# Building the expert token list in two column ranges, with the routing scratch re-laid under the gather slots and the weight-residue steps rescheduled

A Trainium2 kernel in raw Bass, reviewed for correctness before it was run.

## The reference

~~~python
import numpy as np
import jax
import jax.numpy as jnp
def _softmax(x, axis=-1):
    return jax.nn.softmax(x, axis=axis)
def _gelu(x):
    return jax.nn.gelu(x, approximate=True)
def _silu(x):
    return jax.nn.silu(x)
def _sigmoid(x):
    return jax.nn.sigmoid(x)
def _layernorm(x, axis=-1, eps=1e-05):
    m = jnp.mean(x, axis=axis, keepdims=True)
    v = jnp.var(x, axis=axis, keepdims=True)
    return (x - m) / jnp.sqrt(v + eps)
def _scatter_add(tgt, idx, src, axis=0):
    return tgt.at[idx].add(src)
def _segment_sum(src, seg, n):
    return jax.ops.segment_sum(src, seg, n)
kernel_name = 'mk_prb_d1_jaxref_r8_7a434a'
def setup_inputs(seed: int=0):
    np.random.seed(seed)
    _w = jnp.asarray
    def _L0_attn_setup():
        import jax, jax.numpy as jnp
        import numpy as np
        B, N, D = (8, 128, 512)
        H = 8
        HEAD_DIM = D // H
        E = HEAD_DIM // H
        key = jax.random.key(seed)
        ks = jax.random.split(key, 7)
        s = 0.02
        return {'x': jax.random.normal(ks[0], (B, N, D), dtype=jnp.float32), 'Wqk_w': jax.random.normal(ks[1], (2 * HEAD_DIM, D), dtype=jnp.float32) * s, 'Wqk_b': jnp.zeros((2 * HEAD_DIM,), dtype=jnp.float32), 'Wv_w': jax.random.normal(ks[2], (HEAD_DIM, D), dtype=jnp.float32) * s, 'Wv_b': jnp.zeros((HEAD_DIM,), dtype=jnp.float32), 'Wo_w': jax.random.normal(ks[3], (D, HEAD_DIM), dtype=jnp.float32) * s, 'Wo_b': jnp.zeros((D,), dtype=jnp.float32)}
    _L0_attn_in = _L0_attn_setup()
    def _L0_ffn_setup():
        import jax, jax.numpy as jnp
        import numpy as np
        TOP_K = 2
        key = jax.random.key(seed)
        k0, k1, k2 = jax.random.split(key, 3)
        B, S, D, H, E = (4, 256, 512, 512, 8)
        sc = 1.0 / np.sqrt(D).astype(np.float32)
        x = jax.random.normal(k0, (B, S, D), dtype=jnp.float32)
        W_gate = jax.random.normal(k1, (D, E), dtype=jnp.float32) * sc
        b_gate = jnp.zeros((E,), dtype=jnp.float32)
        W_e = jax.random.normal(k2, (E, D, H), dtype=jnp.float32) * sc
        b_e = jnp.zeros((E, H), dtype=jnp.float32)
        return {'x': x, 'W_gate': W_gate, 'b_gate': b_gate, 'W_e': W_e, 'b_e': b_e}
    _L0_ffn_in = _L0_ffn_setup()
    _d = {'L0_attn_x': _L0_attn_in['x'], 'L0_attn_Wqk_w': _L0_attn_in['Wqk_w'], 'L0_attn_Wqk_b': _L0_attn_in['Wqk_b'], 'L0_attn_Wv_w': _L0_attn_in['Wv_w'], 'L0_attn_Wv_b': _L0_attn_in['Wv_b'], 'L0_attn_Wo_w': _L0_attn_in['Wo_w'], 'L0_attn_Wo_b': _L0_attn_in['Wo_b'], 'L0_ffn_W_gate': _L0_ffn_in['W_gate'], 'L0_ffn_b_gate': _L0_ffn_in['b_gate'], 'L0_ffn_W_e': _L0_ffn_in['W_e'], 'L0_ffn_b_e': _L0_ffn_in['b_e']}
    _x0 = _d['L0_attn_x']
    _d['L0_attn_x'] = jax.random.normal(jax.random.fold_in(jax.random.key(seed), 1), (4, 512, 512), dtype=_x0.dtype)
    del _x0
    return _d
def reference(L0_attn_x, L0_attn_Wqk_w, L0_attn_Wqk_b, L0_attn_Wv_w, L0_attn_Wv_b, L0_attn_Wo_w, L0_attn_Wo_b, L0_ffn_W_gate, L0_ffn_b_gate, L0_ffn_W_e, L0_ffn_b_e):
    def _L0_attn_ref(x, Wqk_w, Wqk_b, Wv_w, Wv_b, Wo_w, Wo_b):
        import jax, jax.numpy as jnp
        import numpy as np
        B, N, D = (8, 128, 512)
        H = 8
        HEAD_DIM = D // H
        E = HEAD_DIM // H
        b, n, _ = x.shape
        qk = (x @ Wqk_w.T + Wqk_b).reshape(b, n, H, E, 2)
        q = jnp.transpose(qk[..., 0], (0, 2, 1, 3))
        k = jnp.transpose(qk[..., 1], (0, 2, 1, 3))
        v = (x @ Wv_w.T + Wv_b).reshape(b, n, H, E)
        v = jnp.transpose(v, (0, 2, 1, 3))
        scores = jnp.einsum('bhqd,bhkd->bhqk', q, k)
        attn = jax.nn.softmax(scores, axis=-1) / jnp.asarray(HEAD_DIM ** 0.5, x.dtype)
        out = jnp.einsum('bhsl,bhlv->bhsv', attn, v)
        out = jnp.transpose(out, (0, 2, 1, 3)).reshape(b, n, H * E)
        return out @ Wo_w.T + Wo_b
    def _L0_ffn_ref(x, W_gate, b_gate, W_e, b_e):
        import jax, jax.numpy as jnp
        import numpy as np
        TOP_K = 2
        logits = x @ W_gate + b_gate
        _, top_idx = jax.lax.top_k(logits, TOP_K)
        y_all = jax.nn.relu(jnp.einsum('bsd,edh->bseh', x, W_e) + b_e)
        y = jnp.take_along_axis(y_all, top_idx[..., None], axis=2)
        return y.mean(axis=2)
    x = L0_attn_x
    xn = _layernorm(x, axis=-1)
    x = x + _L0_attn_ref(xn, L0_attn_Wqk_w, L0_attn_Wqk_b, L0_attn_Wv_w, L0_attn_Wv_b, L0_attn_Wo_w, L0_attn_Wo_b) + _L0_ffn_ref(xn, L0_ffn_W_gate, L0_ffn_b_gate, L0_ffn_W_e, L0_ffn_b_e)
    return x
_drawn_inputs = setup_inputs
def setup_inputs(seed=0):
    import zlib
    import numpy as np
    out = dict(_drawn_inputs(seed))
    spreads = {'L0_attn_Wqk_b': (0.0, 0.8),
     'L0_attn_Wv_b': (0.0, 0.8),
     'L0_attn_Wo_b': (0.0, 0.1),
     'L0_ffn_b_gate': (0.0, 0.1),
     'L0_ffn_b_e': (0.0, 0.1)}
    factors = {'L0_attn_Wqk_w': 8.0, 'L0_attn_Wv_w': 8.0, 'L0_attn_Wo_w': 8.0}
    for name, (base, spread) in spreads.items():
        noise = np.random.default_rng([zlib.crc32(name.encode()), seed]).standard_normal(out[name].shape)
        drawn = base * np.exp(spread * noise) if base else spread * noise
        out[name] = jnp.asarray(drawn.astype(out[name].dtype))
    for name, factor in factors.items():
        out[name] = (out[name] * factor).astype(out[name].dtype)
    return out
~~~

## The kernel before

This version passed the check below.

Parts that the change does not touch are left out, as marked.

~~~python
from contextlib import ExitStack
import concourse.bass as bass
from concourse import mybir
F32 = mybir.dt.float32
F32R = mybir.dt.float32r
BF16 = mybir.dt.bfloat16
F16 = mybir.dt.float16
I32 = mybir.dt.int32
U32 = mybir.dt.uint32
ALU = mybir.AluOpType
ACT = mybir.ActivationFunctionType
AX = mybir.AxisListType
P = 128
B, N, D = 4, 512, 512
T = B * N
NT = T // P
KC = D // P
H, HE = 8, 8
HD = H * HE
G = 2
HG = H // G
NE, F = 8, 512
QT = N // P
NS = (2 * T + NE * (P - 1)) // P
NSE = NS + NS % 2
NC = 2 * NT
EPS = 1e-5
BY_128 = 1.5 * 2.0 ** 30
VC = HE + 1
V0 = 2 * HD
GC = V0 + H * VC
PW = GC + NE
RI = 6
RW = 5
RING = 3
GROUPS = ((0, 2), (2, 4), (4, 6), (6, 8), (8, 12), (12, 16))
RX = 14
XF = 12
LATE = 4
NW = 2 * LATE
SCALES_AT = {0: 4, 2: 5}
SPLIT_STEP = dict(zip((5, 7, 9, 11, 13, 15), range(NW - 2)))
W_STEP = {0: 0, 1: 1, 3: 2, 5: 3, 7: 4, 9: 5, 11: 6, 12: 7}
LATE_STEP = {13: (LATE,), 14: (LATE + 1,), 15: (LATE + 2, LATE + 3)}
TOPS_AT = {8: (0,), **{i: (2 * i - 17, 2 * i - 16) for i in range(9, NT)}}
AFTER = NE - 1
K_LAY, Q_LAY = (0, 1, 1, 1), (0, 2, 0, 2)
FREE_0, FREE_1 = NT, 2 * NT
SCORES_AT = 5, 21
FIRST_UNIT_AT = NS - 2
assert SCORES_AT[0] + H * QT // 2 <= SCORES_AT[1] and SCORES_AT[1] + H * QT // 2 <= FIRST_UNIT_AT
FIRST_HALF, HALVES = 2, 48
BY_ROWS = [(b, g) for b in range(B - 1) for g in range(G)]
def attention_and_experts(nc, x, wqk, bqk, wv, bv, wo, bo, wg, bg, we, be, out):
    x_rows = x.rearrange("b n d -> (b n) d")
    out_rows = out.rearrange("b n d -> (b n) d")
    xn_dram = nc.dram_tensor("xn_rows", (T, D), F32).ap()
    y_dram = nc.dram_tensor("expert_rows", (NS * P, F), F32).ap()
    ctx = ExitStack()
    with ctx:
        def sb(name, shape, dt, where=ctx):
            return where.enter_context(nc.sbuf_tensor(name, shape, dt))
        def sem(name):
            return ctx.enter_context(nc.semaphore(name))
# ... lines 65 to 77 left out
        slots_i = sb("slots_i", [P, 2, NT], I32)
        gather_i = sb("gather_i", [P, NS], I32)
        expert_i = sb("expert_i", [P, NS], I32)
        row_mid = sb("row_mid", [P, 4, D], F32)
        chosen_era = ExitStack()
        top_v = sb("top_v", [P, NT, 8], F32, chosen_era)
        top_i = sb("top_i", [P, NT, 8], U32, chosen_era)
        stats = sb("stats", [P, 4, 6], F32, chosen_era)
        mv = sb("mv", [P, NT, 2], F32, chosen_era)
        small = sb("small", [P, 8, NT], F32, chosen_era)
        chosen_era.close()
        v_first_0 = sb("v_first_0", [P, HG, 2 * VC], F32)
        v_second_0 = sb("v_second_0", [P, QT, HG, 2 * VC], F32)
        max_cols = sb("max_cols", [P, G, 2, QT, HG], F32)
        sb("chosen_gap", [P, 2 * NT * 8 + 4 * 6 + NT * 2 + 8 * NT - (1 + QT) * HG * 2 * VC - 2 * H * QT], F32)
        row_max = sb("row_max", [P, 2, H, QT], F32)
        rows_era = ExitStack()
        row_in = sb("row_in", [P, RI, D], F32, rows_era)
        rows_era.close()
        rout = ExitStack()
        hot_tile = sb("hot_tile", [P, NC // 2, NSE, 2], F16, rout)
        hot_val = sb("hot_val", [P, NC // 2, NSE, 2], F16, rout)
        slot_p = sb("slot_p", [P, 2, NT, NE], F32, rout)
        pick = sb("pick", [P, 2, NT, NE], F32, rout)
        mask = sb("mask", [P, NT + 1, NE], BF16, rout)
        mask_last = sb("mask_last", [P, 1, NE], BF16, rout)
        tri = sb("tri", [P, NE, NE], F32, rout)
        ecol = sb("ecol", [P, 4, NE], F32, rout)
        te_cmp = sb("te_cmp", [P, NS, NE], F32, rout)
        te_f = sb("te_f", [P, NS], F32, rout)
        slot_q = sb("slot_q", [P, 2, NC], F16, rout)
        rout.close()
        sb("row_in_place", [P, RI, D], F32)
        turned_era = ExitStack()
        t_hi = sb("t_hi", [P, 2, D], F32R, turned_era)
        t_lo = sb("t_lo", [P, 2, D], F32R, turned_era)
        turned_era.close()
        hot_row = sb("hot_row", [P, NC // 2, P, 2], F16)
        sub = ExitStack()
        ramp_i = sb("ramp_i", [P, P], I32, sub)
        ramp_2 = sb("ramp_2", [P, P, 2], F16, sub)
        token_2 = sb("token_2", [P, 2, NT], F16, sub)
        token_i = sb("token_i", [P, 2, NT], I32, sub)
        wp_hi = sb("wp_hi", [P, KC, PW], F32R, sub)
        wp_lo = sb("wp_lo", [P, KC, PW], F32R, sub)
        bias_p = sb("bias_p", [P, PW], F32, sub)
        sub.close()
# ... lines 125 to 153 left out
        ps_l = ctx.enter_context(nc.psum_tensor("ps_l", [P, 4, 512], F32))
        ps_r = ctx.enter_context(nc.psum_tensor("ps_r", [P, RING, 512], F32))
        ps_o = ctx.enter_context(nc.psum_tensor("ps_o", [P, 512], F32))
        ps_y, ps_t = ps_l[:, 0:2, :], ps_l[:, 2:4, :]
        weights_in = sem("weights_in")
        gate_in = sem("gate_in")
# ... lines 160 to 169 left out
        pool_step = sem("pool_step")
        dve_step = sem("dve_step")
        weights_turned = sem("weights_turned")
        weights_split = sem("weights_split")
# ... lines 174 to 193 left out
        experts_known = sem("experts_known")
        hot_ready = sem("hot_ready")
        pairs_ready = sem("pairs_ready")
        values_hot = sem("values_hot")
        tokens_found = sem("tokens_found")
        gather_ready = sem("gather_ready")
        rows_in = [sem(f"rows_in{s}") for s in range(RI)]
        rows_turned = sem("rows_turned")
# ... lines 202 to 241 left out
        def tile_jobs(n):
            return {14: [("max", 0, 0)], 18: [("k", 1, 0), ("k", 1, 1)],
                    20: [("q", 1, 0), ("q", 1, 1)], 22: [("max", 0, 1)], 30: [("max", 1, 0)], 32: [("k", 2, 0), ("k", 2, 1)],
                    34: [("q", 2, 0), ("q", 2, 1)], FIRST_UNIT_AT: [("first", 0, j) for j in range(HG)]}.get(n, [])
        def batch_scores(b, first, count):
            return [("score", b, HG * (a // (HG * QT)) + a % HG, a // HG % QT) for a in range(first, first + count)]
        def tile_scores(n):
# ... lines 249 to 271 left out
        TAIL = ("o", 0), ("o", 1), ("turn", 0), ("out", 0), ("turn", 1), ("out", 1), ("out", 2), ("out", 3)
        LAST = 2 * HG * B - 1
# ... lines 274 to 286 left out
        KEPT = ("k", "q", "max", "turn", "first")
# ... lines 288 to 345 left out
        def lay_out(eng, step, steps, b, which):
# ... lines 347 to 350 left out
            for at in hi_at:
                eng.tensor_copy(heads[:, :, :, at:at + HE].bitcast(F32R), exact).then_inc(step, 1)
            eng.memset(heads[:, :, :, 0:2], first).then_inc(step, 1)
            steps[0] += 3
            eng.wait_ge(step, steps[0])
# ... lines 356 to 359 left out
        def _(sp):
# ... lines 361 to 385 left out
            def load_bias_e(k):
                es = slice(NE // 2 * k, NE // 2 * (k + 1))
                sp.dma_start(bias_e[:, es, :], be[es, :].rearrange("(a e) h -> a e h", a=1).to_broadcast([P, NE // 2, F])).then_inc(bias_e_in[k], 16)
            sp.wait_ge(projected, NT)
            sp.wait_ge(proj_kept, NT)
# ... lines 391 to 401 left out
            MOVES_AT = {15: (0, 0), 23: (0, 1), 31: (1, 0)}
# ... lines 403 to 431 left out
        def _(pool):
# ... lines 433 to 455 left out
            def pool_scales(g):
# ... lines 457 to 460 left out
                link(pool.tensor_tensor(r, d, small[:, 4, ts], ALU.pow))
                link(pool.tensor_tensor(a, r, d, ALU.mult))
                link(pool.tensor_tensor(d, a, r, ALU.mult))
                link(pool.tensor_scalar(a, d, 0.5, -1.5, ALU.mult, ALU.add))
                link(pool.tensor_tensor(s, a, r, ALU.mult))
                pool.tensor_tensor(small[:, 6, ts], mean, s, ALU.mult).then_inc(norm_ready, 1)
                pool.tensor_scalar(small[:, 5, ts], s, -1.0, None, ALU.mult).then_inc(norm_ready, 1)
            def low_half(c):
                e, half = divmod(c, 2)
                pool.wait_ge(w_in[c % RW], 16 * (c // RW + 1))
# ... lines 471 to 474 left out
            for w in (wp_hi, wp_lo):
                pool.memset(v_columns(w[:])[:, :, :, HE].bitcast(F32), 0.0).then_inc(sums_ready, 1)
            pool.memset(bias_row[:, V0:GC].rearrange("p (h e) -> p h e", e=VC)[:, :, HE], float(HD) ** 0.5).then_inc(sums_ready, 1)
            pool.memset(one_row, 1.0).then_inc(sums_ready, 1)
            link(pool.memset(small[:, 4, :], -0.5))
            root(0)
            root(1)
            pool_scales(2)
            pool_scales(3)
            pool.wait_ge(wo_in, 16)
            pool.tensor_copy(weight_buf(2).rearrange("p (c r k) -> p c r k", c=KC, r=2),
                             weight_buf(3)[:, 0:KC * HD].rearrange("p (c k) -> p c k", c=KC).unsqueeze(2).to_broadcast([P, KC, 2, HD])).then_inc(wo_doubled, 1)
            pool.wait_ge(consts_ready, 6)
            pool.tensor_copy(ramp_2[:], ramp[:].unsqueeze(2).to_broadcast([P, P, 2])).then_inc(pairs_ready, 1)
            pool.tensor_copy(token_2[:], token_i[:]).then_inc(pairs_ready, 1)
            for c in range(NW - 2):
                if c in SCALES_AT:
                    pool_scales(SCALES_AT[c])
                low_half(c)
            pool.wait_ge(projected, NT)
            pool.wait_ge(proj_kept, NT)
            pool.wait_ge(ramp_ready, 4)
            link(pool.memset(lay_0[:], 0.0))
            lay_out(pool, pool_step, steps, 0, "k")
            low_half(NW - 2)
            wait_filled(pool, ("k", 0, 1))
            lay_out(pool, pool_step, steps, 0, "q")
            for s in range(4):
                pool.wait_ge(xn_out[s], 16 * NT // 4)
            pool.wait_ge(xn_made, NT)
            pool.wait_ge(gather_ready, 1)
            def gather(n):
                if n >= RI:
                    pool.wait_ge(rows_turned, n - RI + 1)
                pool.indirect_dma_start(row_in[:, n % RI, :], None, xn_dram,
                                        bass.IndirectOffsetOnAxis(ap=gather_i[:, n:n + 1], axis=0)).then_inc(rows_in[n % RI], 16)
            for n in range(RI):
                if n == 3:
                    low_half(NW - 1)
                    pool.wait_ge(experts_known, 1)
                gather(n)
            pool.wait_ge(half_bias, 1)
            def widen(b):
                tiles = slice(QT * b, QT * (b + 1))
                heads = proj[:, tiles, V0:GC].rearrange("p i (g j e) -> p i g j e", g=G, e=VC)
                pool.tensor_copy(first_values(b)[:, :, 0:VC], heads[:, 0, 0]).then_inc(values_wide, 1)
                pool.tensor_copy(second_values(b)[:, :, :, VC:2 * VC], heads[:, :, 1]).then_inc(values_wide, 1)
            for n in range(NS):
                if n == 10:
                    pool.memset(v_first_0[:, :, VC:2 * VC], 0.0).then_inc(values_wide, 1)
                    pool.memset(v_second_0[:, :, :, 0:VC], 0.0).then_inc(values_wide, 1)
                    widen(0)
                pool.wait_ge(y_relu, n + 1)
                pool.tensor_tensor(row_mid[:, n % 4, :], row_mid[:, n % 4, :], bias_o[:], ALU.add).then_inc(y_done, 1)
                if n + RI < NS:
                    gather(n + RI)
# ... lines 531 to 570 left out
        def _(act):
            def row(ap):
                return ap.rearrange("(a d) -> a d", a=1).to_broadcast([P, ap.shape[0]])
            act.dma_start(weight_buf(0), wqk).then_inc(weights_in, 16)
            act.dma_start(weight_buf(1)[0:HD], wv).then_inc(weights_in, 16)
# ... lines 576 to 578 left out
            def one(ap):
                return ap.rearrange("(a d) -> a d", a=1)
            act.dma_start(bias_row[:, 0:2 * HD], one(bqk)).then_inc(biases_in, 16)
            act.dma_start(bias_row[:, V0:GC].rearrange("p (h e) -> p h e", e=VC)[:, :, 0:HE], one(bv).rearrange("a (h e) -> a h e", e=HE)).then_inc(biases_in, 16)
            act.dma_start(bias_row[:, GC:PW], one(bg)).then_inc(biases_in, 16)
            act.dma_start(weight_buf(3)[:, 0:KC * HD], wo.rearrange("(p c) k -> p (c k)", c=KC)).then_inc(wo_in, 16)
            def split_w(c):
                e, half = divmod(c, 2)
                if c < NW:
                    act.wait_ge(w_in[c % RW], 16 * (c // RW + 1))
                else:
# ... lines 590 to 627 left out
            act.wait_ge(pairs_ready, 2)
            act.activation(ramp_ps, ramp[:, 0:NSE], ACT.Copy).then_inc(ramp_ready, 1)
            act.activation(pairs_ps, ramp_2[:].rearrange("p c k -> p (c k)").bitcast(F32), ACT.Copy).then_inc(ramp_ready, 1)
            act.activation(tokens_ps[:, 0:NC // 2], token_2[:].rearrange("p r i -> p (r i)").bitcast(F32), ACT.Copy).then_inc(ramp_ready, 1)
            act.activation(lower_ps, lower[:], ACT.Copy).then_inc(ramp_ready, 1)
            for c in range(NW - 2, NW):
                split_w(c)
            act.wait_ge(bias_o_in, 16)
# ... lines 636 to 702 left out
            for b in range(B):
                for u in range(2 * HG):
                    n = 2 * HG * b + u
                    for half in range(2):
                        if 2 * n + half > 2:
                            exponentials(n, half)
                        if half == 0:
                            for job in unit_jobs(b, u):
                                if job[0] in KEPT:
                                    keep(*job)
                    if (u == 0 and b >= 1) or (b, u) == (B - 1, HG):
                        keep_o(n)
            for part in range(2):
# ... lines 716 to 718 left out
            for part in range(2):
                wait_tail(act, "turn", part)
                act.activation(o_t[:, query_halves[part]], ps_y[:, part, query_halves[part]], ACT.Copy).then_inc(o_kept, 1)
            act.wait_ge(res_out[(NT - 1) % 4], 16 * ((NT - 1) // 4))
            wait_tail(act, "out", QT - 1)
            act.activation(res[:, (NT - 1) % 4, :], tail_bank(QT - 1), ACT.Copy).then_inc(last_made, 1)
        @block.vector
        def _(dve):
            steps = [0]
            def link(ins):
                steps[0] += 1
                ins.then_inc(dve_step, 1)
                dve.wait_ge(dve_step, steps[0])
            def moments(i):
                x_landed(dve, i)
                link(dve.bn_stats(stats[:, i % 4, :], x_buf(i)))
                dve.bn_aggr(mv[:, i, :], stats[:, i % 4, :]).then_inc(dve_step, 1)
                steps[0] += 1
            def variance(g):
                ts = slice(*GROUPS[g])
                dve.wait_ge(dve_step, steps[0])
                dve.tensor_scalar(ps_o[:, ts], mv[:, ts, 1], EPS, None, ALU.add).then_inc(var_ready, 1)
            ENDS = {end - 1 for first, end in GROUPS[2:]}
            def later_moments(i):
                x_landed(dve, i)
                link(dve.bn_stats(stats[:, i % 4, :], x_buf(i)))
                dve.bn_aggr(mv[:, i, :], stats[:, i % 4, :]).then_inc(var_ready if i in ENDS else dve_step, 1)
                steps[0] += i not in ENDS
            def scales(g):
# ... lines 748 to 751 left out
                dve.wait_ge(root_ready, g + 1)
                link(dve.scalar_tensor_tensor(out=a, in0=r, scalar=-0.5, in1=d, op0=ALU.mult, op1=ALU.mult))
                link(dve.scalar_tensor_tensor(out=c, in0=r, scalar=1.0, in1=a, op0=ALU.mult, op1=ALU.mult))
                link(dve.scalar_tensor_tensor(out=s, in0=c, scalar=1.5, in1=r, op0=ALU.add, op1=ALU.mult))
                dve.scalar_tensor_tensor(out=small[:, 6, ts], in0=mean, scalar=-1.0, in1=s,
                                         op0=ALU.mult, op1=ALU.mult).then_inc(norm_ready, 1)
                dve.tensor_copy(small[:, 5, ts], s).then_inc(norm_ready, 1)
            def low(i):
# ... lines 760 to 764 left out
            def keep_proj(i):
                dve.wait_ge(projected, i + 1)
                if i == 0:
                    dve.wait_ge(bias_kept, 1)
                dve.tensor_tensor(proj[:, i, :], ps_y[:, i % 2, 0:PW], bias_p[:], ALU.add).then_inc(proj_kept, 1)
            def top(i):
                dve.wait_ge(proj_kept, i + 1)
                logits = proj[:, i, GC:PW]
                link(dve.max(top_v[:, i, :], logits))
                dve.max_index(top_i[:, i, :], top_v[:, i, :], logits).then_inc(dve_step, 1)
                steps[0] += 1
            moments(0)
# ... lines 777 to 802 left out
            top_f = ps_o[:, 0:2 * NT].rearrange("p (r i) -> p r i", r=2)
            def choose(first, end, chosen):
                ts = slice(first, end)
                dve.wait_ge(dve_step, steps[0])
                link(dve.tensor_copy(top_f[:, :, ts], top_i[:, ts, 0:2].rearrange("p i r -> p r i")))
                link(dve.tensor_tensor(pick[:, :, ts], ramp[:, 0:NE].unsqueeze(1).unsqueeze(1).to_broadcast([P, 2, end - first, NE]),
                                       top_f[:, :, ts].unsqueeze(3).to_broadcast([P, 2, end - first, NE]), ALU.is_equal))
                dve.tensor_reduce(chosen, pick[:, :, ts].rearrange("p r i e -> p i e r"), AX.X, ALU.max).then_inc(mask_ready, 1)
            dve.wait_ge(consts_ready, 6)
# ... lines 812 to 815 left out
            choose(NT - 1, NT, mask_last[:])
            dve.wait_ge(counted, 1)
            ps_c = ps_y[:, 0, 0:(NT + 1) * NE].rearrange("p (i e) -> p i e", e=NE)
            link(dve.tensor_scalar(ecol[:, 1, :], ps_c[:, NT, :], P / 2 - 0.5, BY_128, ALU.add, ALU.add))
            dve.wait_ge(ramp_ready, 4)
            link(dve.scalar_tensor_tensor(out=tri[:], in0=ecol[:, 1:2, :].to_broadcast([P, NE, NE]), scalar=-BY_128, in1=lower_ps,
                                          op0=ALU.add, op1=ALU.mult))
            link(dve.tensor_reduce(ecol[:, 0, :], tri[:], AX.X, ALU.add))
            link(dve.tensor_tensor(place, ps_c[:, 0:NT, :], ecol[:, 0:1, :].to_broadcast([P, NT, NE]), ALU.add))
            link(dve.tensor_tensor(slot_p[:], place.unsqueeze(1).to_broadcast([P, 2, NT, NE]), pick[:], ALU.mult))
            link(dve.tensor_reduce(slot_f, slot_p[:], AX.X, ALU.add))
            link(dve.tensor_scalar(slot_t, slot_f, 0.5 - P / 2, BY_128, ALU.add, ALU.add))
            link(dve.tensor_scalar(slot_q[:, 1, :], slot_t.rearrange("p r i -> p (r i)"), -BY_128, 1.0 / P, ALU.add, ALU.mult))
            tiles = slot_q[:, 1, :].rearrange("p (j k) -> p j k", k=2)
            rows = slot_q[:, 0, :].rearrange("p (r g k) -> p r g k", r=2, k=2)
            dve.tensor_tensor(hot_tile[:], ramp_pairs[:, 0:NSE, :].unsqueeze(1).to_broadcast([P, NC // 2, NSE, 2]),
                              tiles.unsqueeze(2).to_broadcast([P, NC // 2, NSE, 2]), ALU.is_equal).then_inc(dve_step, 1)
            steps[0] += 1
            link(dve.scalar_tensor_tensor(out=slot_q[:, 0, :], in0=slot_q[:, 1, :], scalar=-float(P), in1=slot_f.rearrange("p r i -> p (r i)"),
                                          op0=ALU.mult, op1=ALU.add))
            dve.tensor_tensor(hot_val[:], hot_tile[:], token_pairs.unsqueeze(2).to_broadcast([P, NC // 2, NSE, 2]), ALU.mult).then_inc(values_hot, 1)
            for g in range(NT // 2):
                dve.tensor_tensor(hot_row[:].rearrange("p (r g) c k -> p r g c k", r=2)[:, :, g],
                                  ramp_pairs.unsqueeze(1).to_broadcast([P, 2, P, 2]),
                                  rows[:, :, g, :].unsqueeze(2).to_broadcast([P, 2, P, 2]), ALU.is_equal).then_inc(hot_ready, 1)
            dve.wait_ge(tokens_found, 1)
            dve.tensor_copy(gather_i[:], ps_y[:, 1, 0:NS]).then_inc(gather_ready, 1)
            link(dve.scalar_tensor_tensor(out=ecol[:, 2, :], in0=ecol[:, 1, :], scalar=-BY_128, in1=ecol[:, 0, :], op0=ALU.add, op1=ALU.add))
            link(dve.tensor_scalar(ecol[:, 3, :], ecol[:, 2, :], 1.0 / P, None, ALU.mult))
            dve.tensor_copy(slots_i[:], slot_f).then_inc(dve_step, 1)
            steps[0] += 1
            link(dve.tensor_tensor(te_cmp[:], ecol[:, 3:4, :].to_broadcast([P, NS, NE]),
                                   ramp_ps[:, 0:NS].unsqueeze(2).to_broadcast([P, NS, NE]), ALU.is_le))
            link(dve.tensor_reduce(te_f[:], te_cmp[:], AX.X, ALU.add))
            dve.tensor_scalar(expert_i[:], te_f[:], float(NE - 1), None, ALU.min).then_inc(experts_known, 1)
            def late_low(c):
                e, half = divmod(c, 2)
                dve.wait_ge(late_in[e - LATE], 16)
                dve.wait_ge(w_hi_made, c + 1)
                cs = slice(2 * half, 2 * half + 2)
                dve.tensor_tensor(w_split[:, e, 1, cs, :], w_split[:, e, 1, cs, :].bitcast(F32), w_split[:, e, 0, cs, :].bitcast(F32),
                                  ALU.subtract).then_inc(w_lo_made, 1)
            dve.wait_ge(wo_split, 1)
            dve.tensor_tensor(by_columns(wo_lo), wo_ps, by_columns(wo_hi).bitcast(F32), ALU.subtract).then_inc(wo_split, 1)
            def rows_low(n):
                dve.wait_ge(rows_hi, n + 1)
                dve.tensor_tensor(t_lo[:, n % 2, :], ps_t[:, n % 2, :], t_hi[:, n % 2, :].bitcast(F32),
                                  ALU.subtract).then_inc(rows_lo, 1)
            for c in range(NW, NW + 2):
                late_low(c)
            dve.wait_ge(experts_known, 1)
            def maximum(item):
                kind, b, h, i = item
                dve.wait_ge(scores_ready, score_no[item] + 1)
                if b >= 2 and item == group_scores[b, 0][0]:
                    dve.wait_ge(max_laid, 2 * (b - 1))
                dve.tensor_reduce(row_max[:, b % 2, h, i:i + 1], ring_bank(item), AX.X, ALU.max).then_inc(freed_by_dve, 1)
            def lay_max(b, g):
                wait_kept(dve, group_scores[b, g][-1])
                mx = row_max[:, b % 2, HG * g:HG * (g + 1), :].rearrange("p h i -> p i h")
                if (b, g) in BY_ROWS:
                    if b >= 1:
                        wait_filled(dve, ("max", b - 1, g))
                    high, rest = max_cols[:, g, 0], max_cols[:, g, 1]
                else:
                    dve.wait_ge(q_laid[b], 1)
                    heads = lay[Q_LAY[b]][:].rearrange("p i (h c) -> p i h c", c=32)[:, :, HG * g:HG * (g + 1), :]
                    high, rest = heads[:, :, :, 0], heads[:, :, :, 1]
                link(dve.tensor_scalar(high.bitcast(F32R), mx, -1.0, None, ALU.mult))
                dve.scalar_tensor_tensor(out=rest, in0=mx, scalar=-1.0, in1=high, op0=ALU.mult, op1=ALU.subtract).then_inc(max_laid, 1)
            for n in range(NS + 1):
                if n < NS:
                    rows_low(n)
                if n == 0:
                    late_low(NW + 2)
                if n >= 1:
                    e = dve.value_load(expert_i[0:1, n - 1:n], min_val=0, max_val=NE - 1)
                    dve.wait_ge(y_made, n)
                    if n > 4:
                        dve.wait_ge(y_out[(n - 1) % 4], 16 * ((n - 1) // 4))
                    if n - 1 in (0, NE // 2):
                        dve.wait_ge(bias_e_in[(n - 1) // (NE // 2)], 16)
                    dve.tensor_tensor(row_mid[:, (n - 1) % 4, :], ps_y[:, (n - 1) % 2, :], bias_e[:, bass.ds(e, 1), :].rearrange("p a h -> p (a h)"),
                                      ALU.add).then_inc(y_biased, 1)
                    if n == NS - 1:
                        lay_max(1, 1)
                    if NW + 2 + n < 2 * NE:
                        late_low(NW + 2 + n)
                    for item in tile_maxima(n - 1):
                        maximum(item)
                        if item == group_scores[item[1], item[2] // HG][-1] and n < NS - 2:
                            lay_max(item[1], item[2] // HG)
            def lay_sums(bank, ts):
                count = ts.stop - ts.start
                sums = bank.rearrange("p (i j c) -> p i j c", j=HG, c=32)[:, ts, :, 0:G * VC].rearrange("p i j (g e) -> p i j g e", g=G)
                exact = o_exact[:, ts].rearrange("p i (g j e) -> p i g j e", g=G, e=HE)
                link(dve.reciprocal(o_inv[:, ts], sums[:, :, :, :, HE]))
                link(dve.tensor_tensor(exact[:, :, 0], sums[:, :, :, 0, 0:HE],
                                       o_inv[:, ts, :, 0].unsqueeze(3).to_broadcast([P, count, HG, HE]), ALU.mult))
                return dve.tensor_tensor(exact[:, :, 1], sums[:, :, :, 1, 0:HE],
                                         o_inv[:, ts, :, 1].unsqueeze(3).to_broadcast([P, count, HG, HE]), ALU.mult)
            def lay_both(b):
                job = ("o", b, 0)
# ... lines 919 to 925 left out
            def lay_o(b, g):
                job = ("o", b, g)
                wait_filled(dve, job)
                sums = ring_bank(job).rearrange("p (i j c) -> p i j c", j=HG, c=32)
                if b >= 1 and g == 0:
                    wait_filled(dve, ("turn", b - 1, 0))
                link(dve.reciprocal(o_inv[:, :, :, 0], sums[:, :, :, HE]))
                cs = slice(g * HG * HE, (g + 1) * HG * HE)
                exact = o_exact[:, :, cs].rearrange("p i (j e) -> p i j e", e=HE)
                dve.tensor_tensor(exact, sums[:, :, :, 0:HE], o_inv[:, :, :, 0].unsqueeze(3).to_broadcast([P, QT, HG, HE]), ALU.mult).then_inc(freed_by_dve, 1)
                wait_kept(dve, job)
                link(dve.tensor_copy(o_tok[:, :, cs].bitcast(F32R), o_exact[:, :, cs]))
# ... lines 938 to 965 left out
            def lay_half(piece):
                wait_tail(dve, "o", piece)
                tiles = range(QT // 2 * piece, QT // 2 * (piece + 1))
                ts = slice(tiles[0], tiles[-1] + 1)
                cs = slice(HG * HE, 2 * HG * HE)
                sums = ps_r[:, piece, :].rearrange("p (i j c) -> p i j c", j=HG, c=32)
                exact = o_exact[:, :, cs].rearrange("p i (j e) -> p i j e", e=HE)
                link(dve.reciprocal(o_inv[:, ts, :, 0], sums[:, ts, :, HE]))
                link(dve.tensor_tensor(exact[:, ts], sums[:, ts, :, 0:HE], o_inv[:, ts, :, 0].unsqueeze(3).to_broadcast([P, QT // 2, HG, HE]), ALU.mult))
                link(dve.tensor_copy(o_tok[:, ts, cs].bitcast(F32R), o_exact[:, ts, cs]))
                dve.tensor_tensor(o_tok[:, ts, HD + HG * HE:HD + 2 * HG * HE], o_exact[:, ts, cs], o_tok[:, ts, cs],
# ... lines 977 to 986 left out
        def _(pe):
            def unread_ones(count):
                for _ in range(count):
                    pe.matmul(ps_r[:, 2, :], ones[:], ones[:].unsqueeze(1).to_broadcast([P, KC, P]), start=True, stop=True)
            pe.wait_ge(consts_ready, 3)
            unread_ones(10)
# ... lines 993 to 1078 left out
            def logits(b, u, half):
# ... lines 1080 to 1085 left out
                else:
                    pe.wait_ge(rows_lo, NS)
                if kt == 0 and half == 0:
                    if (b, g) in BY_ROWS:
                        wait_moved(pe, b, g)
# ... lines 1091 to 1097 left out
            def values(b, u):
                g, kt = divmod(u, QT)
                n = 2 * HG * b + u
                if n == 0:
                    wait_kept(pe, ("first", 0, HG - 1))
                else:
                    pe.wait_ge(exp_done, 2 * n)
# ... lines 1105 to 1108 left out
                both = b < B - 1
                if u == 0 and both:
                    pe.wait_ge(values_wide, 2 * (b + 3 if b else 2))
                by_halves = (b, g) == (B - 1, G - 1)
                if by_halves and kt == 0:
                    wait_kept(pe, [item for item in ring if in_bank[item] == RING - 1][-1])
                for part, cs in enumerate(query_halves if by_halves else [slice(0, N)]):
                    if n == LAST and part == 1:
                        pe.wait_ge(exp_done, 2 * n + 1)
                    for j in range(HG):
                        values_of = proj[:, QT * b + kt, V0 + (g * HG + j) * VC:V0 + (g * HG + j + 1) * VC]
                        if both and g == 1:
                            values_of = second_values(b)[:, kt, j, :]
                        elif both and kt == 0:
                            values_of = first_values(b)[:, j, :]
                        rows = slice(32 * j, 32 * j + (2 * VC if both and (g == 1 or kt == 0) else VC))
                        mm = pe.matmul(last_sums(part)[rows, cs], values_of, probs[:, n % 2, j, cs],
                                       start=(u == 0 if both else kt == 0), stop=(u == 2 * HG - 1 if both else kt == QT - 1))
                    if n == LAST or cs.stop == N:
                        mm.then_inc(pv_done, 1)
            def last_rows(part):
# ... lines 1130 to 1132 left out
                pe.matmul(tail_bank(QT - 1)[:, cs], ident[:], acc[:, NT - 1, cs], start=(part == 0), stop=False)
            def unread(count, columns=D, bank=ps_r[:, 2, :]):
                for _ in range(count):
                    pe.matmul(bank[:, 0:columns], ones[:], ones[:].unsqueeze(1).to_broadcast([P, columns // P, P]), start=True, stop=True)
            pe.wait_ge(wo_doubled, 1)
            pe.wait_ge(lo_made, NT)
# ... lines 1139 to 1141 left out
            pe.wait_ge(mask_ready, 2)
            counts = ps_y[:, 0, 0:(NT + 1) * NE].rearrange("p (i e) -> p i e", e=NE)
            last = NT - 1
            pe.matmul(counts[:, :, :], before[:], mask[:, :, :], start=True, stop=False)
            for i in range(last):
                behind = NT - i
                pe.matmul(counts[:, i + 1:NT + 1, :], ones[:], mask[:, i:i + 1, :].to_broadcast([P, behind, NE]), start=False, stop=False)
            unread(2)
            pe.wait_ge(mask_ready, 3)
            pe.matmul(counts[:, last, :], before[:], mask_last[:, 0, :], start=False, stop=False)
            mm = pe.matmul(counts[:, NT, :], ones[:], mask_last[:, 0, :], start=False, stop=True)
            mm.then_inc(counted, 1)
            unread(12)
            for job in ring[0:2]:
                fill(*job)
            unread(1)
            pe.wait_ge(values_hot, 1)
            for c in range(NC):
                g, r, k = c // 4, c // 2 % 2, c % 2
                if c % 4 == 0:
                    pe.wait_ge(hot_ready, g + 1)
                j = r * NT // 2 + g
                mm = pe.matmul(ps_y[:, 1, 0:NSE], hot_row[:, j, :, k], hot_val[:, j, :, k], start=(c == 0), stop=(c == NC - 1))
            mm.then_inc(tokens_found, 1)
            for job in ring[2:4]:
                fill(*job)
            unread(10, D, ps_y[:, 0, :])
            def turn_rows(n):
                pe.wait_ge(rows_in[n % RI], 16 * (n // RI + 1))
                if n >= 2:
                    pe.wait_ge(rows_lo, n - 1)
                elif n == 1:
                    pe.wait_ge(wo_split, 2)
                for c in range(KC):
                    mm = pe.transpose(ps_t[:, n % 2, c * P:(c + 1) * P], row_in[:, n % RI, c * P:(c + 1) * P], ident[:])
                mm.then_inc(rows_turned, 1)
            pe.wait_ge(experts_known, 1)
            turn_rows(0)
            for n in range(NS):
                last = max(1, min(n, NE - 1))
                e = pe.value_load(expert_i[0:1, n:n + 1], min_val=0, max_val=last)
                if n + 1 < NS:
# ... lines 1184 to 1192 left out
                for c in range(KC):
                    ks = slice(c * P, (c + 1) * P)
                    for a, w in ((t_hi, 0), (t_hi, 1), (t_lo, 0)):
                        rhs = w_split[:, 0:last + 1, w, c, :][:, bass.ds(e, 1), :].rearrange("p a h -> p (a h)")
                        mm = pe.matmul(ps_y[:, n % 2, :], a[:, n % 2, ks], rhs, start=(k == 0), stop=(k == 3 * KC - 1))
                        k += 1
                mm.then_inc(y_made, 1)
                for item in tile_scores(n):
                    scores(item)
                for job in tile_jobs(n):
                    if job[0] == "first":
                        first_logits(job)
                    else:
# ... lines 1206 to 1227 left out
            for kind, part in TAIL:
# ... lines 1229 to 1238 left out
                elif kind == "turn":
                    pe.wait_ge(o_laid, B + 1 + part)
                    for i in range(QT // 2 * part, QT // 2 * (part + 1)):
                        mm = pe.transpose(ps_y[:, part, i * P:(i + 1) * P], o_tok[:, i, :], ident[:])
                    if part == 0:
                        mm.then_inc(misc_filled, 1)
# ... lines 1245 to 1252 left out
_INS = ['L0_attn_x', 'L0_attn_Wqk_w', 'L0_attn_Wqk_b', 'L0_attn_Wv_w', 'L0_attn_Wv_b', 'L0_attn_Wo_w', 'L0_attn_Wo_b',
        'L0_ffn_W_gate', 'L0_ffn_b_gate', 'L0_ffn_W_e', 'L0_ffn_b_e']
_OUTS = [((B, N, D), 'float32')]
def kernel(**inputs):
# ... lines 1257 to 1262 left out
    for name in _INS:
        a = _np.ascontiguousarray(inputs[name])
        arrays[f"in_{name}_dram"] = a
        args.append(nc.dram_tensor(f"in_{name}_dram", a.shape, _mybir.dt.from_np(a.dtype), kind="ExternalInput").ap())
    for i, (shape, dtype) in enumerate(_OUTS):
        dt = _mybir.dt.from_np(_np.dtype(dtype))
        args.append(nc.dram_tensor(f"out_{i}_dram", shape, dt, kind="ExternalOutput").ap())
    attention_and_experts(nc, *args)
    r = _run(nc, [arrays], core_ids=[0])
    return r.results[0]["out_0_dram"]
~~~

## The change

The change lets the first row gathers start sooner. The one-hot token list is computed for the first `NF = 8` slot tiles, and the other 31 tiles follow in a second pass whose vector work and matmuls run behind the first gathers. The routing scratch that shares memory with `row_in` is rearranged so that gather slots 0 to 2 cover only data dead after the first pass, and slots 3 to 5 cover the rest. Pool takes its last two `low_half` steps earlier, and the vector engine's `late_low` steps from 9 on each move one place later.

~~~diff
--- before.py
+++ after.py
@@ -22,8 +22,9 @@
 NE, F = 8, 512
 QT = N // P
 NS = (2 * T + NE * (P - 1)) // P
 NSE = NS + NS % 2
+NF = 8
 NC = 2 * NT
 EPS = 1e-5
 BY_128 = 1.5 * 2.0 ** 30
 VC = HE + 1
@@ -94,19 +95,22 @@
         rows_era = ExitStack()
         row_in = sb("row_in", [P, RI, D], F32, rows_era)
         rows_era.close()
         rout = ExitStack()
-        hot_tile = sb("hot_tile", [P, NC // 2, NSE, 2], F16, rout)
-        hot_val = sb("hot_val", [P, NC // 2, NSE, 2], F16, rout)
+        hot_tile = sb("hot_tile", [P, NC // 2, NF, 2], F16, rout)
+        hot_val = sb("hot_val", [P, NC // 2, NF, 2], F16, rout)
         slot_p = sb("slot_p", [P, 2, NT, NE], F32, rout)
         pick = sb("pick", [P, 2, NT, NE], F32, rout)
         mask = sb("mask", [P, NT + 1, NE], BF16, rout)
         mask_last = sb("mask_last", [P, 1, NE], BF16, rout)
         tri = sb("tri", [P, NE, NE], F32, rout)
+        rout_gap = sb("rout_gap", [P, 3 * D - 2 * NC // 2 * NF - 4 * NT * NE - (NT + 2) * NE // 2 - NE * NE], F32, rout)
         ecol = sb("ecol", [P, 4, NE], F32, rout)
         te_cmp = sb("te_cmp", [P, NS, NE], F32, rout)
         te_f = sb("te_f", [P, NS], F32, rout)
         slot_q = sb("slot_q", [P, 2, NC], F16, rout)
+        hot_tile_2 = sb("hot_tile_2", [P, NC // 2, NSE - NF, 2], F16, rout)
+        hot_val_2 = sb("hot_val_2", [P, NC // 2, NSE - NF, 2], F16, rout)
         rout.close()
         sb("row_in_place", [P, RI, D], F32)
         turned_era = ExitStack()
         t_hi = sb("t_hi", [P, 2, D], F32R, turned_era)
@@ -486,18 +490,18 @@
                              weight_buf(3)[:, 0:KC * HD].rearrange("p (c k) -> p c k", c=KC).unsqueeze(2).to_broadcast([P, KC, 2, HD])).then_inc(wo_doubled, 1)
             pool.wait_ge(consts_ready, 6)
             pool.tensor_copy(ramp_2[:], ramp[:].unsqueeze(2).to_broadcast([P, P, 2])).then_inc(pairs_ready, 1)
             pool.tensor_copy(token_2[:], token_i[:]).then_inc(pairs_ready, 1)
-            for c in range(NW - 2):
+            for c in range(NW - 1):
                 if c in SCALES_AT:
                     pool_scales(SCALES_AT[c])
                 low_half(c)
             pool.wait_ge(projected, NT)
             pool.wait_ge(proj_kept, NT)
             pool.wait_ge(ramp_ready, 4)
             link(pool.memset(lay_0[:], 0.0))
             lay_out(pool, pool_step, steps, 0, "k")
-            low_half(NW - 2)
+            low_half(NW - 1)
             wait_filled(pool, ("k", 0, 1))
             lay_out(pool, pool_step, steps, 0, "q")
             for s in range(4):
                 pool.wait_ge(xn_out[s], 16 * NT // 4)
@@ -509,10 +513,10 @@
                 pool.indirect_dma_start(row_in[:, n % RI, :], None, xn_dram,
                                         bass.IndirectOffsetOnAxis(ap=gather_i[:, n:n + 1], axis=0)).then_inc(rows_in[n % RI], 16)
             for n in range(RI):
                 if n == 3:
-                    low_half(NW - 1)
                     pool.wait_ge(experts_known, 1)
+                    pool.wait_ge(gather_ready, 2)
                 gather(n)
             pool.wait_ge(half_bias, 1)
             def widen(b):
                 tiles = slice(QT * b, QT * (b + 1))
@@ -827,20 +831,26 @@
             link(dve.tensor_scalar(slot_t, slot_f, 0.5 - P / 2, BY_128, ALU.add, ALU.add))
             link(dve.tensor_scalar(slot_q[:, 1, :], slot_t.rearrange("p r i -> p (r i)"), -BY_128, 1.0 / P, ALU.add, ALU.mult))
             tiles = slot_q[:, 1, :].rearrange("p (j k) -> p j k", k=2)
             rows = slot_q[:, 0, :].rearrange("p (r g k) -> p r g k", r=2, k=2)
-            dve.tensor_tensor(hot_tile[:], ramp_pairs[:, 0:NSE, :].unsqueeze(1).to_broadcast([P, NC // 2, NSE, 2]),
-                              tiles.unsqueeze(2).to_broadcast([P, NC // 2, NSE, 2]), ALU.is_equal).then_inc(dve_step, 1)
+            def tiles_hot(hot, first, end):
+                return dve.tensor_tensor(hot[:], ramp_pairs[:, first:end, :].unsqueeze(1).to_broadcast([P, NC // 2, end - first, 2]),
+                                         tiles.unsqueeze(2).to_broadcast([P, NC // 2, end - first, 2]), ALU.is_equal)
+            def tokens_hot(val, hot, count):
+                return dve.tensor_tensor(val[:], hot[:], token_pairs.unsqueeze(2).to_broadcast([P, NC // 2, count, 2]), ALU.mult)
+            tiles_hot(hot_tile, 0, NF).then_inc(dve_step, 1)
             steps[0] += 1
             link(dve.scalar_tensor_tensor(out=slot_q[:, 0, :], in0=slot_q[:, 1, :], scalar=-float(P), in1=slot_f.rearrange("p r i -> p (r i)"),
                                           op0=ALU.mult, op1=ALU.add))
-            dve.tensor_tensor(hot_val[:], hot_tile[:], token_pairs.unsqueeze(2).to_broadcast([P, NC // 2, NSE, 2]), ALU.mult).then_inc(values_hot, 1)
+            tokens_hot(hot_val, hot_tile, NF).then_inc(values_hot, 1)
             for g in range(NT // 2):
                 dve.tensor_tensor(hot_row[:].rearrange("p (r g) c k -> p r g c k", r=2)[:, :, g],
                                   ramp_pairs.unsqueeze(1).to_broadcast([P, 2, P, 2]),
                                   rows[:, :, g, :].unsqueeze(2).to_broadcast([P, 2, P, 2]), ALU.is_equal).then_inc(hot_ready, 1)
             dve.wait_ge(tokens_found, 1)
-            dve.tensor_copy(gather_i[:], ps_y[:, 1, 0:NS]).then_inc(gather_ready, 1)
+            dve.tensor_copy(gather_i[:, 0:NF], ps_y[:, 1, 0:NF]).then_inc(gather_ready, 1)
+            link(tiles_hot(hot_tile_2, NF, NSE))
+            tokens_hot(hot_val_2, hot_tile_2, NSE - NF).then_inc(values_hot, 1)
             link(dve.scalar_tensor_tensor(out=ecol[:, 2, :], in0=ecol[:, 1, :], scalar=-BY_128, in1=ecol[:, 0, :], op0=ALU.add, op1=ALU.add))
             link(dve.tensor_scalar(ecol[:, 3, :], ecol[:, 2, :], 1.0 / P, None, ALU.mult))
             dve.tensor_copy(slots_i[:], slot_f).then_inc(dve_step, 1)
             steps[0] += 1
@@ -856,14 +866,15 @@
                 dve.tensor_tensor(w_split[:, e, 1, cs, :], w_split[:, e, 1, cs, :].bitcast(F32), w_split[:, e, 0, cs, :].bitcast(F32),
                                   ALU.subtract).then_inc(w_lo_made, 1)
             dve.wait_ge(wo_split, 1)
             dve.tensor_tensor(by_columns(wo_lo), wo_ps, by_columns(wo_hi).bitcast(F32), ALU.subtract).then_inc(wo_split, 1)
+            dve.wait_ge(tokens_found, 2)
+            dve.tensor_copy(gather_i[:, NF:NS], ps_y[:, 1, NF:NS]).then_inc(gather_ready, 1)
             def rows_low(n):
                 dve.wait_ge(rows_hi, n + 1)
                 dve.tensor_tensor(t_lo[:, n % 2, :], ps_t[:, n % 2, :], t_hi[:, n % 2, :].bitcast(F32),
                                   ALU.subtract).then_inc(rows_lo, 1)
-            for c in range(NW, NW + 2):
-                late_low(c)
+            late_low(NW)
             dve.wait_ge(experts_known, 1)
             def maximum(item):
                 kind, b, h, i = item
                 dve.wait_ge(scores_ready, score_no[item] + 1)
@@ -886,9 +897,9 @@
             for n in range(NS + 1):
                 if n < NS:
                     rows_low(n)
                 if n == 0:
-                    late_low(NW + 2)
+                    late_low(NW + 1)
                 if n >= 1:
                     e = dve.value_load(expert_i[0:1, n - 1:n], min_val=0, max_val=NE - 1)
                     dve.wait_ge(y_made, n)
                     if n > 4:
@@ -898,10 +909,10 @@
                     dve.tensor_tensor(row_mid[:, (n - 1) % 4, :], ps_y[:, (n - 1) % 2, :], bias_e[:, bass.ds(e, 1), :].rearrange("p a h -> p (a h)"),
                                       ALU.add).then_inc(y_biased, 1)
                     if n == NS - 1:
                         lay_max(1, 1)
-                    if NW + 2 + n < 2 * NE:
-                        late_low(NW + 2 + n)
+                    if NW + 1 + n < 2 * NE:
+                        late_low(NW + 1 + n)
                     for item in tile_maxima(n - 1):
                         maximum(item)
                         if item == group_scores[item[1], item[2] // HG][-1] and n < NS - 2:
                             lay_max(item[1], item[2] // HG)
@@ -1154,19 +1165,23 @@
             unread(12)
             for job in ring[0:2]:
                 fill(*job)
             unread(1)
+            def list_tokens(hot, first, end):
+                for c in range(NC):
+                    g, r, k = c // 4, c // 2 % 2, c % 2
+                    if first == 0 and c % 4 == 0:
+                        pe.wait_ge(hot_ready, g + 1)
+                    j = r * NT // 2 + g
+                    mm = pe.matmul(ps_y[:, 1, first:end], hot_row[:, j, :, k], hot[:, j, :, k], start=(c == 0), stop=(c == NC - 1))
+                mm.then_inc(tokens_found, 1)
             pe.wait_ge(values_hot, 1)
-            for c in range(NC):
-                g, r, k = c // 4, c // 2 % 2, c % 2
-                if c % 4 == 0:
-                    pe.wait_ge(hot_ready, g + 1)
-                j = r * NT // 2 + g
-                mm = pe.matmul(ps_y[:, 1, 0:NSE], hot_row[:, j, :, k], hot_val[:, j, :, k], start=(c == 0), stop=(c == NC - 1))
-            mm.then_inc(tokens_found, 1)
+            list_tokens(hot_val, 0, NF)
             for job in ring[2:4]:
                 fill(*job)
-            unread(10, D, ps_y[:, 0, :])
+            pe.wait_ge(values_hot, 2)
+            list_tokens(hot_val_2, NF, NSE)
+            unread(6, D, ps_y[:, 0, :])
             def turn_rows(n):
                 pe.wait_ge(rows_in[n % RI], 16 * (n // RI + 1))
                 if n >= 2:
                     pe.wait_ge(rows_lo, n - 1)
~~~

## The check

The check is the build for the chip, then a run in the instruction-level simulator with its race detector on. The run must end, and the outputs must be finite and agree with the reference within bounds. The ways it can end:

A. it passes
B. a data race: two accesses to the same memory (SBUF, PSUM or DRAM) that nothing orders, a PSUM bank conflict among them
C. a semaphore race: a wait that different increments can meet, or an increment or clear that is not ordered with a wait and can change what the wait sees
D. deadlock or hang: instructions wait on each other for ever, whether the build finds the cycle, the simulator stops, or the run times out
E. NaN or inf turns up in an output or on the way
F. wrong values: finite, but they differ from the reference by more than the check allows
G. a read of memory that was never written or still holds another tile's data, or an access out of bounds
H. the build refuses the kernel: no space, an operand or instruction that the hardware rules do not allow, or a check of the builder such as low-precision accumulation
I. the chip stops the program with an error

## The review, before the run

**Scratch under `row_in`.** Offsets are floats per partition, before alignment padding. A slot is 512, so slots 0–2 end at 1536 and the tensor at 3072.
- `hot_tile` and `hot_val` take 128 each, ending at 256. `slot_p` ends at 512, `pick` at 768, `mask` at 836, `mask_last` at 840 and `tri` at 904.
- Before alignment padding, `rout_gap` is 1536 − 256 − 512 − 72 − 64 = 632, so `ecol` starts exactly at 1536.
- `te_cmp` ends at 1880, `te_f` at 1919, `slot_q` at 1951, `hot_tile_2` at 2463 and `hot_val_2` at 2975. This fits. Alignment padding would only push the second group up, and 97 floats remain.

**Gathers 0–2 over the first group.** They wait for `gather_ready` 1. The last reads of `slot_p`, `pick` and `tri` are linked DVE operations well before that. `mask` and `mask_last` are finished at `counted`. `hot_val` is finished at `tokens_found` 1, which DVE waits for before its copy.

**Gathers 3–5 over the second group.** They wait for `experts_known`, which covers `ecol`, `te_cmp` and `te_f`. The new `pool.wait_ge(gather_ready, 2)` follows `tokens_found` 2, so PE has read `hot_val_2`. `slot_q[:, 1]` is still intact for `tiles_hot(hot_tile_2, NF, NSE)`, because only row 0 was rewritten.

**PSUM bank `ps_y[:, 1]`.**
- The second list has its own `start`, which clears written-bits for the whole bank but not data (the Trainium skill's "PSUM — Partial Sum Buffer"). Columns 0–7 are a finished group by then.
- PE enters the bank again only after `values_hot` 2. DVE raises that after `tensor_copy(gather_i[:, 0:NF], ...)`, so there is no collision.
- The second copy waits for `tokens_found` 2.
- Tile 1 is the next writer. Before it, `turn_rows(2)` waits for `rows_lo` 1, from a DVE instruction behind that copy. Both orderings rest on DVE finishing in queue order; its queue is strict FIFO.

**`hot_row` under `t_hi`/`t_lo`.** It now lives through the second list. ACT's first `t_hi` write needs a transpose from `turn_rows(0)`, later on PE, so it is safe.

**`gather_i`.** DMAs 0–2 read columns 0–2 while DVE writes columns 8–38, which are disjoint. Gathers from 3 on follow the second copy.

**PSUM constants.** `ramp_pairs` and `token_pairs` are read later than before, but still ahead of `experts_known`. `ramp_ps` already had to survive until then, and PE waits for it before `turn_rows(0)`.

**Semaphore counts.** `values_hot`, `tokens_found` and `gather_ready` each reach 2, each from one engine in program order. The second increment of each follows from the first through the chain.

**Deadlock.**
- DVE's wait for `tokens_found` 2 needs PE to fill `ring[2:4]`, which needs Pool's q layout. That lies before Pool's `gather_ready` waits, so there is no cycle.
- `low_half(6)` and `low_half(7)` need ACT's `split_w(6)` and `split_w(7)`. These come straight after the four `ramp_ready` activations that Pool needs anyway.

**Residue schedule.** `late_low` runs 8 before the loop, 9 at n = 0, then 10–15 at n = 1–6, so all eight remain. Tile m needs 2m + 1: tile 4 gets 9 at iteration 0, tile 5 gets 11 at iteration 2, tile 6 gets 13 at iteration 4, and tile 7 gets 15 at iteration 6. Each iteration from 1 on waits for an earlier tile's `y_made`, so nothing cycles.

**Shapes and numerics.** The moving operands have 8 and 32 columns, matching outputs 0:8 and 8:40. Every product and sum per column is as before.

**Least trust.** Two places depend on lines not shown. One is where `slot_f` sits: the copy to `slots_i` now overlaps the second list, and would collide if `slot_f` were in bank 1. `top_f` sits in `ps_o`, which suggests its neighbours do too. The other is hidden aliasing. `pick` and `mask` now land in slot 1 early, and `low_half(6)` writes `w_split` before Pool waits for `projected`. The shown allocations put nothing else there.

Chances: A 82%, B 8%, C 1%, D 3%, E 1%, F 2%, G 1%, H 2%, I 0%.

Forecast: A

## The result

The version passed the check. It also gave the right result on a Trainium2 chip.

## Which parts matter

Each of these was run through the same check:

- the change without its part at lines 831 to 842 (from `dve.tensor_tensor(hot_tile[:], ramp_pairs[:, 0:NSE, :].unsqueeze(1).to`) of the kernel before: was refused by the build ("AssertionError: tensor_tensor free size mismatch: AP[0] has 256 elements per partition, AP[1] has 1280 elements per partition /   line 1279, in kernel: attention_and_experts(nc, *args) /   line 729, in attention_and_experts: @block.vector")
- the change without its part at lines 860 to 865 (from `def rows_low(n):`) of the kernel before: failed with a data race ("RaceCondition: Single-core race (core 0) / READ(w_split) without proper synchronization with prior op WRITE(w_split) which is DVE instruction #149, but this READ is only synchronized with DVE instructions through #146. / Prior Instruction I-1801 : DVE TensorTensor wait:S[w_hi_made]>=10 out=[dt.float32r@w_split_set+19456:[[32768, 128], [1, 1024]]] in=[dt.float32@w_split_set+19456:[[32768, 128], [1, 1024]], dt.float32@w_split_set+17408:[[32768, 128], [1, 1024]]] op=AluOpType.subtract  update:S[w_lo_made]++1")
- the change without its part at lines 890 to 1168 (from `late_low(NW + 2)`) of the kernel before: was refused by the build ("AssertionError: matmul output free dimension mismatch: expected 8 (rhs free dimension), but got 40 /   line 1281, in kernel: attention_and_experts(nc, *args) /   line 997, in attention_and_experts: @block.tensor")

## Why

It passed the check, and the chip gave the right result. The ordering below is read from the code. The three part runs test only some of it.

**Scratch re-laid under `row_in`.** A gather slot is 512 floats per partition. `hot_tile` through `tri` take 128 + 128 + 256 + 256 + 68 + 4 + 64 = 904 floats. Before alignment padding, `rout_gap` adds 632, so `ecol` starts exactly at 1536, where slot 3 begins.
- Gathers 0 to 2 therefore touch only first-pass data. They wait for `gather_ready` 1, which DVE raises behind `dve.wait_ge(tokens_found, 1)`.
- Without `rout_gap`, `ecol` would start inside slot 1. Gather 1 could then overwrite it while DVE still needs it for `te_cmp`. Not run.

**Gathers 3 to 5 over the second group.** `hot_tile_2` and `hot_val_2` lie inside slots 3 to 5. `experts_known` does not cover PE's read of `hot_val_2`, because DVE raises it before it waits for `tokens_found` 2. The added `pool.wait_ge(gather_ready, 2)` closes this, since that increment stands behind `dve.wait_ge(tokens_found, 2)`. It also orders the later gathers behind columns 8 to 38 of `gather_i`. Dropping that wait would leave gathers 4 and 5 unordered with PE's second list. Not run.

**Bank `ps_y[:, 1]`.** PE starts the second list after `pe.wait_ge(values_hot, 2)`. DVE raises that behind its copy of columns 0 to 7, so PE's write and DVE's read do not meet. The second `start` clears written-bits, not data. If PE skipped the wait for 2, it could read an unfinished `hot_val_2` and write the bank while DVE reads it. Not run.

**No cycle.** PE fills `ring[2:4]` and then waits for `values_hot` 2. DVE reaches that increment after `tokens_found` 1, which PE raised before the fills. Pool's two `lay_out` calls for batch 0 stand before its `gather_ready` waits. The bodies of `fill` and `wait_filled` are left out, so here the passing run closes the point.

**Residue steps.** `late_low` runs 8 before the loop, 9 at n = 0, and 10 to 15 at n = 1 to 6, so each index runs once.
- The run without the part at lines 860 to 865 keeps the old pair 8 and 9 while the loop starts again at 9. It failed with "READ(w_split) without proper synchronization"; the prior write waits for "S[w_hi_made]>=10", which is `late_low(9)`.
- The text does not name the reader. That version also lacks the second `gather_i` copy, so `gather_ready` stays at 1 and Pool cannot issue gather 3. PE then cannot reach expert 4, which leaves DVE's repeated `late_low(9)` as the reader, by inference.
- A repeat would also subtract the high part twice. That version would hang at `gather_ready` 2 as well; the race was reported first.

**Shapes.** The other two runs show that the halves must change together. The old DVE code on the small tile gave 256 against 1280 elements (16·8·2 against 16·40·2). The old PE loop gave 8 against 40 columns. Both stopped in the build, so they say nothing about ordering.

**Not settled.** No run isolates `rout_gap`, the wait for `gather_ready` 2, the wait for `values_hot` 2 or the moved `low_half` calls. The place of `slot_f` and PE's waits on the weight residues are in left-out lines. The check found nothing wrong there, but the printed code does not show why.

## On a chip

The waits order PE's second list against DVE's two copies out of `ps_y[:, 1]`, whatever the timing. DVE also reads `slot_f`, `ramp_ps` and `wo_ps` while that list may be running, and the places of these are not printed. They would matter if one lay in that bank: the Trainium skill's "PSUM — Partial Sum Buffer" says accesses of two engines that meet in one bank and quadrant raise an error and can return wrong data, sometimes with no error near the edge of the overlap. The stated chip result was right, so nothing of that kind spoiled it; whether other inputs or timings would behave the same is not shown.

## The review in hindsight

The forecast was right. The deciding step was the offset count, "so `ecol` starts exactly at 1536", joined to the observation that `pool.wait_ge(gather_ready, 2)` follows `tokens_found` 2. Together they show which scratch each gather slot covers and which increment protects slots 3 to 5.

The residue count, "8 before the loop, 9 at n = 0, then 10–15 at n = 1–6, so all eight remain", proved to matter. The run without the part at lines 860 to 865 repeats index 9 and fails with a race on `w_split`.

Its argument on `low_half(6)`, that ACT's splits come straight after activations "that Pool needs anyway", also holds. Between Pool's loop and `pool.wait_ge(ramp_ready, 4)` stand only waits, so moving the need earlier adds no cycle through the shown lines.

The review named two doubts, the place of `slot_f` and hidden aliasing, and both rest on left-out lines. The passing run answered them; the printed code could not.

## What to carry to other kernels

When one pass is split in two and its scratch shares memory with a DMA target, compute every offset against the slot edges, then name for each slot the increments that cover every engine's last access to what lies there. When steps in a software schedule move by one place, list every index over the prologue and all loop trips: here the version with one part left out scheduled one in-place subtraction twice, and a race on its buffer was what the check reported. Producer and consumer sizes of a split tile must change together; a half-applied change was refused by the build in both cases run.
